# A change to a kernel

A Trainium2 kernel in raw Bass. Each change is traced through the code before it is run; then its result is given, and at the end why.

## The inputs

From the reference program:

~~~python
kernel_name = 'mk_adaln_d2_jaxref_r8_912b45'
~~~

The reference program's inputs, by name, type and shape:

~~~text
L0_attn_x: float32 [2, 2048, 128]
L0_attn_Wq: float32 [128, 128]
L0_attn_Wk: float32 [128, 128]
L0_attn_Wv: float32 [128, 128]
L0_ffn_w_gate: float32 [352, 128]
L0_ffn_w_up: float32 [352, 128]
L0_ffn_w_down: float32 [128, 352]
L0_c: float32 [2, 128]
L0_wmod: float32 [128, 768]
L1_attn_qk: float32 [128, 128]
L1_attn_ov: float32 [128, 128]
L1_ffn_gate_w: float32 [8, 128]
L1_ffn_lb_bias: float32 [8]
L1_ffn_expert_gate_w: float32 [8, 64, 128]
L1_ffn_expert_up_w: float32 [8, 64, 128]
L1_ffn_expert_down_w: float32 [8, 128, 64]
L1_ffn_shared_gate_w: float32 [128, 128]
L1_ffn_shared_up_w: float32 [128, 128]
L1_ffn_shared_down_w: float32 [128, 128]
L1_c: float32 [2, 128]
L1_wmod: float32 [128, 768]
~~~

## The kernel

This version passes the check below. Parts that the changes do not touch are left out, as marked.

~~~python
from contextlib import ExitStack
import concourse.bass as bass
import numpy as np
from concourse import mybir
P = 128
BATCH, SEQ, D = 2, 2048, 128
TILES = SEQ // P
GROUP = 4
GROUPS = TILES // GROUP
BANK = 512
INNER = 352
BLOCK = 16
EXPERTS, EI, SI = 8, 64, 128
PAIRS = EXPERTS // 2
UNITS = PAIRS + 1
# ... lines 16 to 19 left out
ROUND = 1.5 * 2.0 ** 22
TIES_DOWN = 1.0 - 2.0 ** -22
EXPONENT = 0x7F800000
ODD = V_W = P + 1
ALU = mybir.AluOpType
ACT = mybir.ActivationFunctionType
AX = mybir.AxisListType
F32, BF16, I32 = mybir.dt.float32, mybir.dt.bfloat16, mybir.dt.int32
F32R = mybir.dt.float32r
def score_chunks(layer, i):
    w = (i + 1) * P
    chunks = [(c, min(BANK, w - c)) for c in range(0, w, BANK)]
    if layer == 0 and i < TILES - 1:
# ... lines 33 to 42 stand in the diff
        for i in range(TILES):
            out[layer, i] = total
            total += lists(layer, i)
    return out, total
SCORES_BEFORE, SCORES = before(lambda l, i: len(score_chunks(l, i)))
TURNS_BEFORE, TURNS = before(lambda l, i: len(turn_chunks(l, i)))
SLOTS = 2 * TILES
FFN_LAG, DOWN_LAG = 6, 8
def group_at(slot, first):
    g, off = divmod(slot - first, GROUP)
    return g if off == 0 and 0 <= g < GROUPS else None
def early_group(slot, first):
    g, off = divmod(slot - first, 2)
    return g if off == 0 and 1 <= g < GROUPS else None
def input_turns(slot):
    firsts = (("fp4_in", FFN_LAG), ("norm2", DOWN_LAG + GROUP + 1), ("norm3", TILES + GROUP + 2))
    turns = [(kind, group_at(slot, first)) for kind, first in firsts if group_at(slot, first) is not None]
    if slot == NEXT_SLOT:
        turns.append(("next", 0))
    return turns if early_group(slot, K0_SLOT) is None else [("norm0", early_group(slot, K0_SLOT))] + turns
K0_SLOT, Q0_SLOT, V0_SLOT = -2, -1, 0
NEXT_SLOT = SLOTS - GROUP
# ... lines 65 to 73 left out
def turn_order():
    order = []
    for s in range(SLOTS):
        order += input_turns(s)
        for c in range(len(turn_chunks(*divmod(s, TILES)))):
            order.append(("probs", s, c))
            if c == 0 and ffn_tile(s, DOWN_LAG) is not None:
                order.append(("hq", s - DOWN_LAG))
    return order + [("norm3", GROUPS - 1)]
TURN_AT = {key: n + 1 for n, key in enumerate(turn_order())}
IN_TURN = len(TURN_AT)
XN_ORDER = []
for _s in range(SLOTS + 2):
    for _kind, _slot in (("norm2", NORM2_SLOT + 1), ("norm3", NORM3_SLOT + 2)):
        if group_at(_s, _slot) is not None:
            XN_ORDER.append((_kind, group_at(_s, _slot)))
XN_AT = {key: n for n, key in enumerate(XN_ORDER)}
Q_READY = 3 * GROUPS
# ... lines 92 to 98 stand in the diff
    with ctx:
        def sb(name, shape, dt=F32):
            return ctx.enter_context(nc.sbuf_tensor(name, shape, dt))
        def sem(name):
            return ctx.enter_context(nc.semaphore(name))
        x_sb = sb("x_sb", [P, BATCH * TILES, P])
        rope_cos = sb("rope_cos", [P, SEQ])
        rope_sin = sb("rope_sin", [P, SEQ])
# ... lines 107 to 113 stand in the diff
        fp4_s = sb("fp4_s", [P, 3, FP4_BLOCKS])
        ov_raw = sb("ov_raw", [P, P])
        wqT, wqrT, wkT, wkrT = (sb(n, [P, P]) for n in ("wqT", "wqrT", "wkT", "wkrT"))
        wv_g = sb("wv_g", [P, BATCH, P])
        qk_sb = sb("qk_sb", [P, P])
# ... lines 119 to 129 left out
        ident = sb("ident", [P, P])
        ident_b = sb("ident_b", [P, P], BF16)
        ones = sb("ones", [P, P])
        mask0 = sb("mask0", [P, P + 2], BF16)
        mask1 = sb("mask1", [P, P], BF16)
# ... lines 135 to 146 left out
        mod_now = sb("mod_now", [P, len(COLUMNS)])
        hT = sb("hT", [P, SEQ])
        hT_all = sb("hT_all", [P, BATCH * SEQ])
        fp4_raw, fp4_abs = hT_all[:, 0:FP4_W], hT_all[:, FP4_W:2 * FP4_W]
        q_parts, k_parts, h_parts = ([sb(f"{n}_high", [P, SEQ], F32R), sb(f"{n}_low", [P, SEQ], F32R)]
# ... lines 152 to 157 stand in the diff
        fp4_d = probs[:, 1, 0:BATCH * INNER].rearrange("p (b n) -> p b n", b=BATCH)
        silu_cb = probsT[:, 0, :].rearrange("p (n d) -> p n d", d=P)
        wmod_sb = hT_all[:, 2 * FP4_W:2 * FP4_W + 12 * P].rearrange("p (l n) -> p l n", l=2)
        up_t, low_t = hT[:, 2 * BANK:3 * BANK], hT[:, 3 * BANK:4 * BANK]
        row_max = sb("row_max", [P, 2, GROUP])
# ... lines 163 to 165 left out
        qa = sb("qa", [P, BANK])
        qp = sb("qp", [P, BANK])
        ha = sb("ha", [P, INNER])
        hp = sb("hp", [P, INNER])
        qs = sb("qs", [P, 3, BANK // BLOCK])
# ... lines 171 to 182 left out
        unselT = v_sb[:].rearrange("p t n -> p (t n)")[:, 0:SEQ].bitcast(BF16)
# ... lines 184 to 187 left out
        moe_s, moe_y = (probs[:, 0, n * 2 * BANK:(n + 1) * 2 * BANK].rearrange("p (k n) -> p k n", n=BANK)
                        for n in range(2))
        moe_h = probs[:, 1, :].rearrange("p (k n) -> p k n", n=BANK)
        moe_h_parts = [t[:].rearrange("p (k n) -> p k n", n=BANK) for t in k_parts]
        moe_in = q_parts[0][:].rearrange("p (k part n) -> p k part n", part=2, n=BANK)
        moe_w = [t[:, 0:3 * UNITS * P] for t in h_parts]
        DOWN_AT = 2 * UNITS * P
        ps = ctx.enter_context(nc.psum_tensor("ps", [P, 8 * BANK], F32))
        def bank(n, a=0, b=BANK, rows=P):
            return ps[0:rows, n * BANK + a:n * BANK + b]
        TURN, OUT_AT, GATE, UP = 4, 5, 6, 7
        DOWN = slice(2 * P, 3 * P)
# ... lines 200 to 211 left out
        zeroed = sem("zeroed")
# ... lines 213 to 222 left out
        v_proj_ready = sem("v_proj_ready")
        roped = sem("roped")
        q_ready = sem("q_ready")
        q_high = sem("q_high")
        keys_ready = sem("keys_ready")
# ... lines 228 to 233 stand in the diff
        exp_done = sem("exp_done")
        turned = sem("turned")
        copied = sem("copied")
        tanh_ready = sem("tanh_ready")
        var_ready = [sem(f"var_ready_{k}") for k in range(3)]
# ... lines 239 to 245 left out
        x_attn = sem("x_attn")
# ... lines 247 to 280 left out
        def fp4_rows(name):
            return [fp4_q[0:rows, fp4_at[name] + k * P:fp4_at[name] + (k + 1) * P] for k, rows in enumerate(K_SIZE)]
        blocks = lambda t: t.rearrange("p (k e) -> p k e", e=BLOCK)
        fp4_wide = lambda k: fp4_s[:, k, :].unsqueeze(2).to_broadcast([P, FP4_BLOCKS, BLOCK])
        SETUP_T = [[raw[:, RAW_AT["wq"], :], raw[:, RAW_AT["wk"], :], raw[0:EXPERTS, RAW_AT["gate_w"], :]],
                   [wv_s[:, b, :] for b in range(BATCH)],
                   fp4_rows("g"), fp4_rows("u")] + \
            [[fp4_d[:, b, k * P:k * P + rows] for k, rows in enumerate(K_SIZE)] for b in range(BATCH)]
        block = ctx.enter_context(nc.Block())
        @block.sync
        def _(sp):
            for l, c in enumerate((c0, c1)):
                sp.dma_start(raw[2 * l:2 * l + 2, RAW_AT["c"], :], c).then_inc(c_loaded, 16)
            for l, w in enumerate((wmod0, wmod1)):
                sp.dma_start(wmod_sb[:, l, :], w).then_inc(c_loaded, 16)
            for name, w in (("wq", wq), ("wk", wk), ("wv", wv)):
                sp.dma_start(raw[:, RAW_AT[name], :], w).then_inc(attn_w_loaded, 16)
            sp.dma_start(raw[0:EXPERTS, RAW_AT["gate_w"], :], gate_w).then_inc(attn_w_loaded, 16)
            def load_x(b, t, n, loaded):
                sp.dma_start(x_sb[:, b * TILES + t:b * TILES + t + n, :], x_view[:, b, t:t + n]).then_inc(loaded, 16)
            def load_rope(a, z, loaded):
                sp.dma_start(rope_cos[:, a:z], cos[:, a:z]).then_inc(loaded, 16)
                sp.dma_start(rope_sin[:, a:z], sin[:, a:z]).then_inc(loaded, 16)
            load_x(0, 0, TILES // 2, x_first_loaded)
            whole = INNER // P
            for name, w in (("g", w_gate), ("u", w_up)):
                at = fp4_at[name]
                sp.dma_start(fp4_raw[:, at:at + whole * P].rearrange("p (k h) -> p k h", h=P),
                             w[0:whole * P, :].rearrange("(k p) h -> p k h", p=P)).then_inc(fp4_w_loaded, 16)
                sp.dma_start(fp4_raw[0:INNER - whole * P, at + whole * P:at + (whole + 1) * P],
                             w[whole * P:, :]).then_inc(fp4_w_loaded, 16)
            sp.dma_start(fp4_raw[:, fp4_at["d"]:], w_down).then_inc(fp4_w_loaded, 16)
            load_rope(0, BANK, rope_first_loaded)
            load_x(0, TILES // 2, TILES // 2, x_loaded)
            sp.dma_start(qk_sb[:], qk).then_inc(layer1_w_loaded, 16)
            sp.dma_start(ov_raw[:], ov).then_inc(layer1_w_loaded, 16)
# ... lines 317 to 322 stand in the diff
                if n < 2:
                    sp.dma_start(moe_raw[:, at + 1:at + UNITS, :],
                                 pairs.rearrange("(q a) i h -> (a i) q h", a=2)).then_inc(moe_w_loaded, 16)
                else:
                    sp.dma_start(moe_raw[:, at + 1:at + UNITS, :].rearrange("h q (a i) -> h (q a) i", a=2),
                                 pairs.rearrange("e h i -> h e i")).then_inc(moe_w_loaded, 16)
            with sp.Fori(0, BATCH) as b:
                for g in range(GROUPS):
                    sp.wait_ge(out_ready, b * GROUPS + g + 1)
                    sp.dma_start(out_view[:, bass.ds(b * TILES + g * GROUP, GROUP), :],
                                 x_sb[:, bass.ds(b * TILES + g * GROUP, GROUP), :]).then_inc(out_stored, 16)
            sp.wait_ge(out_stored, 16 * BATCH * GROUPS)
        @block.gpsimd
        def _(pool):
            pool.memset(ident[:], 0.0).then_inc(zeroed, 1)
            for name in ("g", "u"):
                at = fp4_at[name] + (K_TILES - 1) * P
                pool.wait_ge(zeroed, 1 + (name == "u"))
                pool.memset(fp4_raw[K_SIZE[-1]:P, at:at + P], 0.0).then_inc(zeroed, 1)
            pool.wait_ge(zeroed, 3)
            pool.memset(mask0[:], 0.0).then_inc(zeroed, 1)
            pool.memset(mask1[:], 0.0).then_inc(zeroed, 1)
            pool.memset(half[:], -0.5).then_inc(zeroed, 1)
            pool.memset(ones[:], 1.0).then_inc(zeroed, 1)
            pool.memset(v_sb[:, :, P:V_W], 1.0).then_inc(zeroed, 1)
            pool.memset(unpick[:], 0.0).then_inc(zeroed, 1)
            pool.iota(priority[:], pattern=[[-1, EXPERTS]], base=EXPERTS, channel_multiplier=0,
                      allow_small_or_imprecise_dtypes=True).then_inc(zeroed, 1)
            pool.wait_ge(zeroed, 10)
            pool.affine_select(out=ident[:], in_=ident[:], compare_op=ALU.not_equal, fill=1.0, base=0,
                               pattern=[[-1, P]], channel_multiplier=1).then_inc(consts, 1)
            pool.affine_select(out=mask0[:], in_=mask0[:], compare_op=ALU.is_ge, fill=-BIG, base=1,
                               pattern=[[-1, P + 2]], channel_multiplier=1).then_inc(consts, 1)
            pool.affine_select(out=mask1[:], in_=mask1[:], compare_op=ALU.is_ge, fill=-BIG, base=0,
                               pattern=[[-1, P]], channel_multiplier=1).then_inc(consts, 1)
            uv = unpick[:].rearrange("p q (a i) -> p q a i", a=2)
            pool.affine_select(out=uv, in_=uv, compare_op=ALU.not_equal, fill=-BIG, base=0,
# ... lines 360 to 365 stand in the diff
            rsqrt_at(2, 1)
            rsqrt_at(2, 2)
            pool.wait_ge(fp4_scaled, 1)
            pool.tensor_tensor(fp4_q, fp4_q, fp4_abs, ALU.add).then_inc(fp4_rounded, 1)
            pool.wait_ge(fp4_rounded, 1)
            pool.tensor_tensor(fp4_q, fp4_q, fp4_abs, ALU.subtract).then_inc(fp4_rounded, 1)
            pool.wait_ge(fp4_rounded, 2)
            pool.tensor_tensor(blocks(fp4_q), blocks(fp4_q), fp4_wide(1), ALU.mult).then_inc(fp4_rounded, 1)
            with pool.Fori(0, BATCH) as b:
                def rsqrt(kind, n):
                    rsqrt_at(kind, b * NORM_GROUPS[kind] + n + 1)
                def modulate_1(g):
# ... lines 378 to 380 left out
                    pool.tensor_tensor(h, h, row(1), ALU.mult).then_inc(h_step, 1)
                    pool.wait_ge(h_step, b * 2 * GROUPS + 2 * g + 1)
                    pool.tensor_tensor(h, h, row(0), ALU.add).then_inc(h_step, 1)
                def hq_scaled(n):
# ... lines 385 to 387 left out
                    pool.tensor_tensor(hq[:, n % 2, :], ha[:], hp[:], ALU.add).then_inc(hq_step, 1)
# ... lines 389 to 392 left out
                    pool.tensor_tensor(blocks, blocks, qh[:, 2, :].unsqueeze(2).to_broadcast(
                        [P, INNER // BLOCK, BLOCK]), ALU.mult).then_inc(hq_ready, 1)
                def xq_scaled(g):
# ... lines 396 to 398 left out
                    pool.tensor_tensor(xq[:], qa[:], qp[:], ALU.add).then_inc(xq_step, 1)
# ... lines 400 to 403 left out
                    pool.tensor_tensor(blocks, blocks, qs[:, 2, :].unsqueeze(2).to_broadcast(
                        [P, GROUP * P // BLOCK, BLOCK]), ALU.mult).then_inc(xq_ready, 1)
                def rope_sum(g, which):
                    total = rope_t[:, 2 * which, :]
                    pool.wait_ge(roped, b * 4 * GROUPS + 4 * g + 2 * which + 2)
                    pool.tensor_tensor(total, total, rope_t[:, 2 * which + 1, :], ALU.add).then_inc(rope_summed, 1)
                def rope_low(g, which):
                    high, low = (t[:, g * BANK:(g + 1) * BANK] for t in (k_parts, q_parts)[which])
                    pool.wait_ge(rope_high, b * ROPE_SUMS + 2 * (g - 1) + which + 1)
                    pool.tensor_tensor(low, rope_t[:, 2 * which, :], high.bitcast(F32), ALU.subtract).then_inc(q_ready, 1)
                def keys_low(g):
                    cols = slice(g * BANK, (g + 1) * BANK)
                    pool.wait_ge(copied, b * IN_TURN + TURN_AT["norm2", g] + 1)
                    pool.tensor_tensor(h_parts[1][:, cols], hT[:, cols], h_parts[0][:, cols].bitcast(F32),
                                       ALU.subtract).then_inc(keys_ready, 1)
                for s in range(SLOTS):
                    at = lambda first: group_at(s, first)
# ... lines 421 to 449 left out
        def _(pe):
            pe.wait_ge(consts, 5)
            pe.wait_ge(c_loaded, 64)
            pe.transpose(bank(TURN, 0, 2 * BATCH), raw[0:2 * BATCH, RAW_AT["c"], :],
                         ident[0:2 * BATCH, 0:2 * BATCH]).then_inc(setup_pe, 1)
            pe.wait_ge(setup_act, 1)
            for n, (l, chunk) in enumerate(COLUMNS):
                mm = pe.matmul(bank(3, 2 * n, 2 * n + 2), wmod_sb[:, l, chunk * P:(chunk + 1) * P],
                               silu_c[:, 2 * l:2 * l + 2], start=True, stop=True)
            mm.then_inc(setup_pe, 1)
# ... lines 460 to 462 left out
            for b in range(BATCH):
                mm = pe.matmul(bank(2, b * P, (b + 1) * P), silu_cb[:, 2 + b, :], wmod_sb[:, 1, 2 * P:3 * P],
                               start=True, stop=True)
            mm.then_inc(setup_pe, 1)
            def turn_normed(g):
                for t in range(GROUP):
                    mm = pe.transpose(bank(TURN, t * P, (t + 1) * P), xn[:, g, t * P:(t + 1) * P], ident[:])
                mm.then_inc(turned, 1)
            def project_0(g, which):
                for dst, w in zip((GATE, UP), ((wkT, wkrT), (wqT, wqrT))[which]):
                    pe.matmul(bank(dst), w[:], hT[:, g * BANK:(g + 1) * BANK], start=True, stop=True).then_inc(proj_ready, 1)
            pe.wait_ge(attn_w_loaded, 16 * 4)
            for n, group in enumerate(SETUP_T):
                if n == 2:
# ... lines 477 to 479 left out
                    pe.wait_ge(copied, 1)
# ... lines 481 to 492 left out
                for k, src in enumerate(group):
                    mm = pe.transpose(bank(TURN + n % GROUP, k * P, k * P + src.shape[0], src.shape[1]), src,
                                      ident[0:src.shape[0], 0:src.shape[0]])
                mm.then_inc(setup_pe, 1)
            pe.wait_ge(setup_act, 1 + len(SETUP_T))
            def score_products(s, c):
                layer, i = divmod(s, TILES)
                keys = (k_parts, h_parts)[layer]
                start, width = score_chunks(layer, i)[c]
                last = c == len(score_chunks(layer, i)) - 1
                full = width // P * P
                tile = slice(i * P, (i + 1) * P)
                def products(cols, stop):
                    passes = ((0, 0), (0, 1), (1, 0))
                    for n, (q, k) in enumerate(passes):
# ... lines 508 to 521 stand in the diff
                    mm = pe.matmul(bank(UP, t * P, (t + 1) * P), hT[:, (g * GROUP + t) * P:(g * GROUP + t + 1) * P],
                                   weights[:, bass.ds(batch, 1), :].rearrange("p a n -> p (a n)"),
                                   start=True, stop=True)
                mm.then_inc(v_proj_ready, 1)
            def first_values_and_scores(b, batch):
                pe.wait_ge(roped, (b + 1) * 4 * GROUPS + 4)
# ... lines 528 to 532 left out
            with pe.Fori(0, BATCH) as b:
                def bank_free(key):
                    pe.wait_ge(copied, b * IN_TURN + TURN_AT[key])
                def out_of_bank(key):
                    pe.wait_ge(copied, b * IN_TURN + TURN_AT[key] + 1)
                def turn_group(key):
                    kind, g = key
                    if kind == "fp4_in":
                        pe.wait_ge(xq_ready, b * GROUPS + g + 1)
                        bank_free(key)
                        for t in range(GROUP):
                            mm = pe.transpose(bank(TURN, t * P, (t + 1) * P), xq[:, t * P:(t + 1) * P], ident[:])
                        mm.then_inc(turned, 1)
# ... lines 546 to 554 left out
                def project_0_in(s):
                    k, q, v = (early_group(s, first) for first in (K0_SLOT, Q0_SLOT, V0_SLOT))
# ... lines 557 to 561 left out
                    if k is not None:
                        out_of_bank(("norm0", k))
                        pe.wait_ge(v_ready, b * 2 * GROUPS + k)
# ... lines 565 to 577 left out
                def scores(s, c):
                    layer, i = divmod(s, TILES)
                    done = min(c, len(score_chunks(*divmod(s - 1, TILES))) - 1)
                    pe.wait_ge(exp_done, b * SCORES + SCORES_BEFORE[divmod(s - 1, TILES)] + done + 1)
                    if i % GROUP == 0 and c == 0:
                        pe.wait_ge(q_ready, b * Q_READY + (2 * GROUPS + i // GROUP + 1 if layer else 2 * (i // GROUP) + 2))
                        if layer:
                            pe.wait_ge(keys_ready, b * GROUPS + i // GROUP + 1)
                    if layer == 0 and i % GROUP == GROUP - 1 and i + 1 < TILES and c == 0:
                        pe.wait_ge(q_ready, b * Q_READY + 2 * (i // GROUP) + 3)
                    score_products(s, c)
# ... lines 589 to 601 stand in the diff
                        pe.wait_ge(x_attn, b * SLOTS + s)
                    if s > DOWN_LAG:
                        pe.wait_ge(x_ffn, b * TILES + min(s - DOWN_LAG, TILES))
                def values(s, c):
                    layer, i = divmod(s, TILES)
                    out_of_bank(("probs", s, c))
# ... lines 608 to 619 stand in the diff
                    g, t = divmod(n, GROUP)
                    if t == 0:
                        out_of_bank(("fp4_in", g))
                    if n >= 1:
                        pe.wait_ge(gu_used, b * TILES + n)
                    if v1_group(n + FFN_LAG) is not None:
                        pe.wait_ge(v_ready, b * 2 * GROUPS + GROUPS + v1_group(n + FFN_LAG) + 1)
# ... lines 627 to 631 left out
                    if early_group(s, V0_SLOT) is not None:
                        pe.wait_ge(v_ready, b * 2 * GROUPS + early_group(s, V0_SLOT) + 1)
# ... lines 634 to 639 left out
                def turn_hq(n):
                    pe.wait_ge(hq_ready, b * TILES + n + 1)
                    bank_free(("hq", n))
                    for k, size in enumerate(K_SIZE):
                        mm = pe.transpose(bank(TURN, k * P, (k + 1) * P, size),
                                          hq[:, n % 2, k * P:k * P + size], ident[:])
                    mm.then_inc(turned, 1)
                def down(n):
                    out_of_bank(("hq", n))
                    outputs_read(n + DOWN_LAG)
                    for k, size in enumerate(K_SIZE):
                        mm = pe.matmul(bank(OUT_AT, DOWN.start, DOWN.stop), hqT[0:size, k * P:(k + 1) * P],
                                       w_dg[0:size, bass.ds(b, 1), k, :].rearrange("p a n -> p (a n)"),
                                       start=(k == 0), stop=(k == K_TILES - 1))
                    mm.then_inc(down_ready, 1)
                def project_1(s):
# ... lines 656 to 659 left out
                    if g is not None:
                        pe.matmul(bank(GATE), qk_sb[:], hT[:, g * BANK:(g + 1) * BANK],
# ... lines 662 to 666 left out
                def logits(g):
# ... lines 668 to 672 left out
                    if g < 3:
                        pe.wait_ge(v_ready, b * 2 * GROUPS + GROUPS + min(g + 3, GROUPS))
                    for t in range(GROUP):
                        mm = pe.matmul(bank(UP, t * EXPERTS, (t + 1) * EXPERTS), hT_group[:, t * P:(t + 1) * P],
                                       router_T[:], start=True, stop=True)
                    mm.then_inc(logits_ready, 1)
                for s in range(SLOTS):
# ... lines 680 to 706 left out
                pe.wait_ge(v_ready, (b + 1) * 2 * GROUPS + 1)
# ... lines 708 to 710 left out
            pe.wait_ge(copied, BATCH * IN_TURN + 1)
            for n in range(3 * UNITS):
                mm = pe.transpose(bank(4 + n // GROUP, n % GROUP * P, (n % GROUP + 1) * P), moe_raw[:, n, :], ident[:])
            mm.then_inc(moe_w_turned, 1)
            pe.wait_ge(unsel_ready, 1)
            for t in range(BATCH * TILES):
                half_bank = bank(t // 8, (t % 8) * EI, (t % 8 + 1) * EI).bitcast(BF16)
                mm = pe.transpose(half_bank, unsel[:, t, :], ident_b[:])
                if t % TILES == TILES - 1:
                    mm.then_inc(unsel_turned, 1)
# ... lines 721 to 723 left out
            with pe.Fori(0, BATCH) as b:
                def moe_gate_up(n):
                    g, u = divmod(n, UNITS)
                    pair = 2 * (n % 2)
                    if n >= 2:
                        pe.wait_ge(moe_product, b * UNITS * GROUPS + n - 1)
# ... lines 730 to 744 left out
                def moe_out(n):
                    g, u = divmod(n, UNITS)
                    pe.wait_ge(moe_h_ready, b * UNITS * GROUPS + n + 1)
# ... lines 748 to 750 left out
                    three_passes(bank(6), DOWN_AT + u * P, high, low, u == 0, u == UNITS - 1).then_inc(moe_down, 1)
                def turn_y(g):
# ... lines 753 to 755 left out
                    for t in range(GROUP):
                        mm = pe.transpose(bank(TURN + g % 2, t * P, (t + 1) * P), moe_y[:, g % 2, t * P:(t + 1) * P],
                                          ident[:])
                    mm.then_inc(moe_turned, 1)
# ... lines 760 to 772 left out
        def _(act):
            act.wait_ge(setup_pe, 1)
            act.activation(silu_c[:], bank(TURN, 0, 2 * BATCH), ACT.Silu).then_inc(setup_act, 1)
            def turned_group(n):
                act.wait_ge(setup_pe, n + 4)
                return bank(TURN + n % GROUP)
            src = turned_group(0)
            for n, (plain, rot) in enumerate(((wqT, wqrT), (wkT, wkrT))):
                cols = src[:, n * P:(n + 1) * P]
                act.activation(plain[:], cols, ACT.Copy)
                from_pairs, to_pairs = (t.rearrange("p (i two) -> p i two", two=2) for t in (cols, rot[:]))
                act.activation(to_pairs[:, :, 0], from_pairs[:, :, 1], ACT.Copy, scale=-1.0)
                act.activation(to_pairs[:, :, 1], from_pairs[:, :, 0], ACT.Copy)
            act.activation(router_T[:], src[:, 2 * P:2 * P + EXPERTS], ACT.Copy).then_inc(setup_act, 1)
            act.activation(wv_g[:].rearrange("p b n -> p (b n)"), turned_group(1)[:, 0:BATCH * P],
                           ACT.Copy).then_inc(setup_act, 1)
            act.wait_ge(turned, 1)
            act.activation(hT[:, 0:BANK], bank(TURN), ACT.Identity, scale=mod_col[:, 0, 1:2],
                           bias=mod_col[:, 0, 0:1]).then_inc(copied, 1)
            act.wait_ge(fp4_rounded, 3)
            for b in range(BATCH):
                act.activation(fp4_d[:, b, :], fp4_q[:, fp4_at["d"]:], ACT.Copy,
                               scale=mod_col[:, b, GB0:GB0 + 1]).then_inc(fp4_gated, 1)
            for n in range(2):
                act.activation(w_guT[:, n * INNER:(n + 1) * INNER], turned_group(2 + n)[:, 0:INNER],
                               ACT.Copy).then_inc(setup_act, 1)
            for b in range(BATCH):
                src = turned_group(4 + b).rearrange("p (k n) -> p k n", n=P)
                act.activation(w_dg[:, b, 0:K_TILES - 1, :], src[:, 0:K_TILES - 1, :], ACT.Copy)
                act.activation(w_dg[0:K_SIZE[-1], b, K_TILES - 1, :], src[0:K_SIZE[-1], K_TILES - 1, :],
                               ACT.Copy).then_inc(setup_act, 1)
            def put_v_at(g, n):
                act.wait_ge(v_proj_ready, n + 1)
                act.activation(v_sb[:, g * GROUP:(g + 1) * GROUP, 0:P],
                               bank(UP).rearrange("p (t d) -> p t d", d=P), ACT.Copy).then_inc(v_ready, 1)
            def first_exp(b):
                start, width = score_chunks(0, 0)[0]
                act.wait_ge(max_ready, (b + 1) * SLOTS + 1)
                act.activation(probs[:, 0, start:start + width], ps[:, start:start + width], ACT.Exp,
# ... lines 812 to 814 left out
            with act.Fori(0, BATCH) as b:
                def filled(key):
                    act.wait_ge(turned, b * IN_TURN + TURN_AT[key] + 1)
                def copy_group(key):
                    kind, g = key
                    filled(key)
                    if kind == "fp4_in":
                        act.activation(xqT[:], bank(TURN), ACT.Copy).then_inc(copied, 1)
# ... lines 823 to 826 left out
                    cols = slice(g * BANK, (g + 1) * BANK)
                    if kind == "norm2":
                        act.activation(h_parts[0][:, cols], bank(TURN), ACT.Identity, **args)
                    if kind != "norm3":
                        act.activation(hT[:, cols], bank(TURN), ACT.Identity, **args).then_inc(copied, 1)
                        return
                    if g:
# ... lines 834 to 839 stand in the diff
                    if early_group(s, V0_SLOT) is not None:
                        put_v(early_group(s, V0_SLOT), early_group(s, V0_SLOT))
                    if g is not None:
                        act.wait_ge(proj_ready, b * 5 * GROUPS + 4 * GROUPS + g + 1)
                        act.activation(q_parts[0][:, g * BANK:(g + 1) * BANK], bank(GATE), ACT.Copy,
                                       scale=float(D) ** -0.5).then_inc(q_high, 1)
                    if v is not None:
                        put_v(v, GROUPS + v)
                def exp(s, c):
                    start, width = score_chunks(*divmod(s, TILES))[c]
                    if c == 0:
                        act.wait_ge(max_ready, b * SLOTS + s + 1)
                        if s >= 2:
                            last = len(turn_chunks(*divmod(s - 2, TILES))) - 1
                            act.wait_ge(turned, b * IN_TURN + TURN_AT["probs", s - 2, last] + 1)
                    width = min(width, SEQ - start)
                    act.activation(probs[:, s % 2, start:start + width], ps[:, start:start + width], ACT.Exp,
# ... lines 857 to 862 left out
                def copy_hq(n):
                    filled(("hq", n))
                    act.activation(hqT[:, 0:2 * P], bank(TURN, 0, 2 * P), ACT.Copy)
                    act.activation(hqT[0:K_SIZE[2], 2 * P:3 * P], bank(TURN, 2 * P, 3 * P, K_SIZE[2]),
                                   ACT.Copy).then_inc(copied, 1)
                def copy_probs(s, c):
                    layer, i = divmod(s, TILES)
                    n = TURNS_BEFORE[layer, i] + c
                    filled(("probs", s, c))
# ... lines 872 to 885 stand in the diff
                                   ACT.Copy).then_inc(rope_high, 1)
                act.activation(mod_now[:], mod_col[:, bass.ds(b, 1), :].rearrange("p a n -> p (a n)"), ACT.Copy)
                act.activation(mod_next[:], mod_col[:, bass.ds(BATCH - 1 - b, 1), :].rearrange("p a n -> p (a n)"),
                               ACT.Copy).then_inc(setup_act, 1)
                act.wait_ge(setup_act, b + 1 + 1 + len(SETUP_T))
                for s in range(SLOTS):
# ... lines 892 to 916 left out
                act.wait_ge(copied, b * IN_TURN + IN_TURN + 1)
# ... lines 918 to 920 left out
            act.activation(moe_w[0][:, 0:DOWN_AT + P], ps[:, 4 * BANK:4 * BANK + DOWN_AT + P],
                           ACT.Copy).then_inc(moe_w_ready, 1)
            for n in range(BATCH):
                act.wait_ge(unsel_turned, n + 1)
                act.activation(unselT[:, n * SEQ:(n + 1) * SEQ], ps[:, n * SEQ // 2:(n + 1) * SEQ // 2].bitcast(BF16),
                               ACT.Copy).then_inc(unselT_ready, 1)
            with act.Fori(0, BATCH) as b:
                N = UNITS * GROUPS
                def put_y(g):
                    act.wait_ge(moe_down, b * N + (g + 1) * UNITS)
                    if g >= 2:
                        act.wait_ge(moe_turned, b * GROUPS + g - 1)
                    act.activation(moe_y[:, g % 2, :], bank(6), ACT.Copy, scale=gb_now[:, 0:1]).then_inc(moe_y_ready, 1)
# ... lines 934 to 939 left out
                act.activation(gb_now[:], mod_col[:, bass.ds(b, 1), GB1:GB1 + 1].rearrange("p a n -> p (a n)"),
                               ACT.Copy).then_inc(gb_ready, 1)
                act.wait_ge(gb_ready, b + 1)
                for n in range(N):
# ... lines 944 to 948 left out
                    act.activation(moe_h_parts[0][:, n % MOE_DEPTH, :], moe_h[:, n % MOE_DEPTH, :],
                                   ACT.Copy).then_inc(moe_h_high, 1)
# ... lines 951 to 954 left out
        def _(dve):
            steps = [0]
            def link(ins):
                steps[0] += 1
                ins.then_inc(dve_step, 1)
                dve.wait_ge(dve_step, steps[0])
            dve.wait_ge(setup_act, 1)
            dve.wait_ge(zeroed, 10)
            for n in range(2 * BATCH):
                last = dve.tensor_scalar(silu_cb[:, n, :], ones[:], silu_c[:, n:n + 1], None, ALU.mult)
            last.then_inc(setup_dve, 1)
# ... lines 966 to 975 left out
            def send_statistics(kind, link):
                carry_wait()
                for k in range(GROUP):
                    ins = dve.bn_aggr(mv[:, kind, k, :], bn[:, kind, k, :])
                link(ins)
                dve.tensor_scalar(veps[:, kind, :], mv[:, kind, :, 1], LN_EPS, None, ALU.add).then_inc(var_ready[kind], 1)
            def first_tile(batch, t):
                return x_sb[:, bass.ds(batch * TILES + t, 1), :].rearrange("p t d -> p (t d)")
            def first_statistics(batch, g, link):
                for t in range(GROUP):
                    ins = dve.bn_stats(bn[:, 2, t, :], first_tile(batch, g * GROUP + t))
                link(ins)
                send_statistics(2, link)
            def first_normalise(b, batch, g):
                dve.wait_ge(rstd_ready[2], (b + 1) * GROUPS + g + 1)
                for t in range(GROUP):
                    ins = dve.tensor_scalar(xn[:, g, t * P:(t + 1) * P], first_tile(batch, g * GROUP + t), mv[:, 2, t, 0:1],
                                            rstd[:, 2, t:t + 1], ALU.subtract, ALU.mult)
                ins.then_inc(xn0_ready, 1)
            def first_rotate(b, which, link):
                high, low = (t[:, 0:BANK] for t in (k_parts, q_parts)[which])
                total = rope_t[:, 2 * which, :]
                for n in range(2):
                    dve.wait_ge(proj_ready, (b + 1) * 5 * GROUPS + 2 * which + n + 1)
                    dve.tensor_tensor(rope_t[:, 2 * which + n, :], bank((GATE, UP)[n]),
                                      (rope_cos, rope_sin)[n][:, 0:BANK], ALU.mult).then_inc(roped, 1)
# ... lines 1002 to 1014 left out
            for b in range(BATCH):
                last = dve.tensor_scalar(wv_s[:, b, :], raw[:, RAW_AT["wv"], :], mod_col[:, b, GA0:GA0 + 1], None,
                                         ALU.mult)
            last.then_inc(setup_dve, 1)
# ... lines 1019 to 1028 left out
            dve.tensor_scalar(fp4_abs, fp4_abs, 1.0, ROUND, ALU.max, ALU.mult).then_inc(fp4_scaled, 1)
# ... lines 1030 to 1044 left out
            def first_maximum(b):
                start, width = score_chunks(0, 0)[0]
# ... lines 1047 to 1051 left out
            with dve.Fori(0, BATCH) as b:
                count = [0]
                def link(ins):
                    count[0] += 1
                    ins.then_inc(dve_step, 1)
                    dve.wait_ge(dve_step, b * STEPS_PER_BATCH + setup_steps + count[0])
                def x_tile(t, n=1):
                    return x_sb[:, bass.ds(b * TILES + t, n), :].rearrange("p t d -> p (t d)")
                def statistics(kind, tiles):
                    for t in tiles:
                        ins = dve.bn_stats(bn[:, kind, t % GROUP, :], x_tile(t))
                    if t % GROUP == GROUP - 1:
                        link(ins)
                        send_statistics(kind, link)
                def normalise(kind, n, g):
                    dve.wait_ge(rstd_ready[kind], b * NORM_GROUPS[kind] + n + 1)
                    for t in range(GROUP):
                        ins = dve.tensor_scalar(xn[:, g, t * P:(t + 1) * P], x_tile(g * GROUP + t), mv[:, kind, t, 0:1],
                                                rstd[:, kind, t:t + 1], ALU.subtract, ALU.mult)
                    return ins
                def normalise_in_slot(s):
                    at = lambda first: group_at(s, first + 1)
# ... lines 1074 to 1081 left out
                def rotate(g, which, banks):
                    cols = slice(g * BANK, (g + 1) * BANK)
                    if g >= 1:
                        dve.wait_ge(q_ready, b * Q_READY + 2 * g - 1 + which)
                    for n in range(2):
                        dve.wait_ge(proj_ready, b * 5 * GROUPS + 4 * g + 2 * which + n + 1)
                        dve.tensor_tensor(rope_t[:, 2 * which + n, :], bank(banks[n]),
                                          (rope_cos, rope_sin)[n][:, cols], ALU.mult).then_inc(roped, 1)
                def norm_0_statistics(g):
                    statistics(2, range(g * GROUP, (g + 1) * GROUP))
                def maximum(s, c):
                    chunks = score_chunks(*divmod(s, TILES))
                    start, width = chunks[c]
                    dve.wait_ge(scores_ready, b * SCORES + SCORES_BEFORE[divmod(s, TILES)] + c + 1)
                    single = len(chunks) == 1
# ... lines 1097 to 1099 left out
                    ins = dve.tensor_reduce(dst, ps[:, start:start + width], AX.X, ALU.max, negate=single)
                    if single:
                        ins.then_inc(max_ready, 1)
                    else:
                        ins.then_inc(max_part, 1)
                        if c == len(chunks) - 1:
                            dve.wait_ge(max_part, b * MAX_PARTS + parts_before[divmod(s, TILES)] + len(chunks))
                            dve.tensor_reduce(neg_max[:, s % 2:s % 2 + 1], row_max[:, s % 2, 0:len(chunks)], AX.X,
                                              ALU.max, negate=True).then_inc(max_ready, 1)
                def finish(s):
# ... lines 1110 to 1115 stand in the diff
                    if ffn_tile(s, DOWN_LAG) is not None:
                        add_down(s - DOWN_LAG)
                    dve.wait_ge(x_attn, b * SLOTS + s + 1)
                    carry_wait()
                    statistics(0, [i])
                    if ffn_tile(s, DOWN_LAG) is not None:
                        statistics(1, [s - DOWN_LAG])
                def quantise(a, m, src, n_blocks, scales, last_wait):
# ... lines 1124 to 1127 left out
                    link(dve.tensor_scalar(scales[:, 2, :], scales[:, 0, :], 1.0 / 6.0, 1e-12, ALU.mult, ALU.max))
                    link(dve.reciprocal(scales[:, 1, :], scales[:, 2, :]))
                    link(dve.scalar_tensor_tensor(
                        out=by_block(a), in0=by_block(src), scalar=TIES_DOWN,
                        in1=scales[:, 1, :].unsqueeze(2).to_broadcast([P, n_blocks, BLOCK]), op0=ALU.mult, op1=ALU.mult))
                    link(dve.tensor_scalar(m.bitcast(I32), a.bitcast(I32), EXPONENT, None,
                                           ALU.bitwise_and))
                    last = dve.tensor_scalar(m, m, 1.0, ROUND, ALU.max, ALU.mult)
                    return last
# ... lines 1137 to 1142 left out
                def combine(n):
                    dve.wait_ge(tanh_ready, b * TILES + n + 1)
                    link(dve.scalar_tensor_tensor(out=silu_g[:, n % 2, :], in0=silu_g[:, n % 2, :], scalar=1.0,
                                                  in1=bank(GATE, 0, INNER), op0=ALU.add, op1=ALU.mult))
                    dve.scalar_tensor_tensor(out=silu_g[:, n % 2, :], in0=silu_g[:, n % 2, :], scalar=0.5,
                                             in1=bank(UP, 0, INNER), op0=ALU.mult, op1=ALU.mult).then_inc(gu_used, 1)
# ... lines 1149 to 1154 left out
                def add_down(n):
                    dve.wait_ge(down_ready, b * TILES + n + 1)
                    dve.tensor_tensor(x_tile(n), x_tile(n), bank(OUT_AT, DOWN.start, DOWN.stop),
                                      ALU.add).then_inc(x_ffn, 1)
                    dve.wait_ge(x_ffn, b * TILES + n + 1)
                def take_logits(g):
                    dve.wait_ge(copied, b * IN_TURN + TURN_AT["norm3", g] + 1)
                    dve.tensor_copy(hT_all[:, bass.ds(b * SEQ + g * BANK, BANK)], hT_group[:])
                    dve.wait_ge(logits_ready, b * GROUPS + g + 1)
                    dve.tensor_tensor(logits_sb[:, bass.ds(b * TILES + g * GROUP, GROUP), :], bank(UP, 0, GROUP * EXPERTS).rearrange(
                        "p (t e) -> p t e", e=EXPERTS), lb_row[:].unsqueeze(1).to_broadcast([P, GROUP, EXPERTS]),
                                      ALU.add).then_inc(logits_sum, 1)
                def q_low(g):
                    cols = slice(g * BANK, (g + 1) * BANK)
                    dve.wait_ge(q_high, b * GROUPS + g + 1)
                    dve.scalar_tensor_tensor(out=q_parts[1][:, cols], in0=bank(GATE), scalar=float(D) ** -0.5,
                                             in1=q_parts[0][:, cols].bitcast(F32), op0=ALU.mult,
                                             op1=ALU.subtract).then_inc(q_ready, 1)
                link(dve.tensor_copy(mod_row_now[:], mod_row[:, bass.ds(b, 1), :, :].rearrange("p a k n -> p (a k) n")))
                for s in range(SLOTS):
                    following = len(score_chunks(*divmod(s + 1, TILES))) if s + 1 < SLOTS else 0
# ... lines 1176 to 1209 left out
            def link(ins):
                steps[0] += 1
                ins.then_inc(dve_step, 1)
                dve.wait_ge(dve_step, steps[0])
# ... lines 1214 to 1217 left out
            scores, key, first, second, rest, weight = rt
# ... lines 1219 to 1225 left out
            def split_input(b, g):
# ... lines 1227 to 1229 left out
                if g >= 2:
                    dve.wait_ge(moe_gu_ready, b * UNITS * GROUPS + (g - 1) * UNITS)
# ... lines 1232 to 1240 left out
            dve.tensor_scalar(unsel[:, :, 0:EXPERTS], key, -1.0, 1.0, ALU.mult, ALU.add).then_inc(unsel_ready, 1)
# ... lines 1242 to 1253 left out
            dve.tensor_reduce(totals[:, EXPERTS:2 * EXPERTS], key.rearrange("p t e -> p e t"), AX.X,
                              ALU.add).then_inc(totals_ready, 1)
# ... lines 1256 to 1275 left out
            with dve.Fori(0, BATCH) as b:
# ... lines 1277 to 1282 left out
                def add_y(g):
                    dve.wait_ge(moe_turned, b * GROUPS + g + 1)
                    tiles = x_sb[:, bass.ds(b * TILES + g * GROUP, GROUP), :].rearrange("p t d -> p (t d)")
                    dve.tensor_tensor(tiles, tiles, bank(TURN + g % 2), ALU.add).then_inc(out_ready, 1)
                for n in range(N):
# ... lines 1288 to 1290 left out
                    dve.tensor_tensor(moe_h[:, n % MOE_DEPTH, :], moe_s[:, n % 2, :], bank(2 * (n % 2) + 1),
                                      ALU.mult).then_inc(moe_product, 1)
# ... lines 1293 to 1312 left out
def kernel(**inputs):
# ... lines 1314 to 1317 left out
    for name in _INS:
        a = np.ascontiguousarray(inputs[name])
        arrays[f"in_{name}"] = a
        args.append(nc.dram_tensor(f"in_{name}", a.shape, mybir.dt.from_np(a.dtype), kind="ExternalInput").ap())
    tables = []
    for name, a in zip(("cos", "sin"), rope_tables()):
        arrays[f"table_{name}"] = a
        tables.append(nc.dram_tensor(f"table_{name}", a.shape, F32, kind="ExternalInput").ap())
# ... lines 1326 to 1329 left out
~~~

## The check

Each version is built for the chip and then run in the instruction-level simulator with its race detector on. The run must end, and the outputs must be finite and agree with the reference within bounds. A version can fail by a data race, a semaphore race, a deadlock, NaN or inf, wrong values, a read of memory that it has not written, or a refusal by the build. The simulator fills memory that was never written with NaN and refuses most reads of bytes that still belong to an earlier tile.

## Change 1, to the kernel above

~~~diff
--- before.py
+++ after.py
@@ -33,10 +33,10 @@
         chunks[-1] = (chunks[-1][0], chunks[-1][1] + 1)
     return chunks
 def turn_chunks(layer, i):
-    tiles = [(j, P) for j in range(i + 1)]
-    if layer == 0 and i < TILES - 1:
-        tiles.append((i + 1, 1))
+    tiles = list(range(i + 1))
     return [tiles[c:c + GROUP] for c in range(0, len(tiles), GROUP)]
+def looks_ahead(layer, i):
+    return layer == 0 and i < TILES - 1
 def before(lists):
     total, out = 0, {}
     for layer in range(2):
@@ -92,7 +92,7 @@
 ROPE_SUMS = 2 * (GROUPS - 1)
 NORM_GROUPS = (2 * GROUPS, GROUPS, GROUPS)
 parts_before, MAX_PARTS = before(lambda l, i: len(score_chunks(l, i)) if len(score_chunks(l, i)) > 1 else 0)
-STEPS_PER_BATCH = 185
+STEPS_PER_BATCH = 200
 def build(nc, x, cos, sin, wq, wk, wv, w_gate, w_up, w_down, c0, wmod0, qk, ov, gate_w, lb_bias,
           e_gate, e_up, e_down, s_gate, s_up, s_down, c1, wmod1, out):
     ctx = ExitStack()
@@ -107,7 +107,8 @@
         RAW = ["c", "wq", "wk", "wv", "gate_w"]
         raw = sb("raw", [P, len(RAW), P])
         RAW_AT = {name: n for n, name in enumerate(RAW)}
-        moe_raw = sb("moe_raw", [P, 3 * UNITS, P])
+        late = sb("late", [P, TILES * V_W])
+        moe_raw = late[:, 0:3 * UNITS * P].rearrange("p (n d) -> p n d", d=P)
         wv_s = sb("wv_s", [P, BATCH, P])
         FP4_W = 2 * K_TILES * P + INNER
         FP4_BLOCKS = FP4_W // BLOCK
@@ -152,6 +153,8 @@
                                      for n in ("q", "k", "h"))
         rope_t = sb("rope_t", [P, 4, BANK])
         v_sb = sb("v_sb", [P, TILES, V_W])
+        EDGE = slice(P - 32, P)
+        v_edge = late[:].rearrange("p (t n) -> p t n", n=V_W)
         probs = sb("probs", [P, 2, SEQ])
         probsT = sb("probsT", [P, 4, BANK])
         fp4_q = probs[:, 0, 0:FP4_W]
@@ -228,6 +231,7 @@
         rope_summed = sem("rope_summed")
         rope_high = sem("rope_high")
         v_ready = sem("v_ready")
+        v_edge_loaded = sem("v_edge_loaded")
         scores_ready = sem("scores_ready")
         max_part = sem("max_part")
         max_ready = sem("max_ready")
@@ -317,6 +321,18 @@
             sp.dma_start(lb_row[:], lb_bias.partition_broadcast(P)).then_inc(layer1_w_loaded, 16)
             load_rope(BANK, SEQ, rope_loaded)
             load_x(1, 0, TILES, x_loaded)
+            def edge_rows(g):
+                tiles = slice(g * GROUP, (g + 1) * GROUP)
+                sp.dma_start(v_edge[P - 1:P, tiles, :], v_sb[0:1, tiles, :]).then_inc(v_edge_loaded, 16)
+            sp.wait_ge(zeroed, 11)
+            for b in range(BATCH):
+                for g in range(GROUPS):
+                    sp.wait_ge(v_ready, b * 2 * GROUPS + g + 1)
+                    if b and g == 0:
+                        sp.wait_ge(x_attn, b * SLOTS)
+                    edge_rows(g)
+            sp.wait_ge(v_edge_loaded, BATCH * 16 * GROUPS)
+            sp.wait_ge(x_attn, (BATCH - 1) * SLOTS + TILES)
             for n, (shared, pairs) in enumerate(((s_gate, e_gate), (s_up, e_up), (s_down, e_down))):
                 at = n * UNITS
                 sp.dma_start(moe_raw[:, at, :], shared).then_inc(moe_w_loaded, 16)
@@ -360,6 +376,7 @@
                                pattern=[[-2, PAIRS], [-1, 2], [0, EI]], channel_multiplier=1).then_inc(consts, 1)
             pool.wait_ge(consts, 4)
             pool.tensor_copy(ident_b[:], ident[:]).then_inc(consts, 1)
+            pool.memset(late[:], 0.0).then_inc(zeroed, 1)
             def rsqrt_at(kind, n):
                 pool.wait_ge(var_ready[kind], n)
                 pool.tensor_tensor(rstd[:, kind, :], veps[:, kind, :], half[:], ALU.pow).then_inc(rstd_ready[kind], 1)
@@ -508,14 +525,16 @@
                         mm = pe.matmul(ps[:, cols], q_parts[q][:, tile], keys[k][:, cols],
                                        start=(n == 0), stop=(stop and n == len(passes) - 1))
                     return mm
-                mm = products(slice(start, start + full), not last)
+                beyond = 2 if width > full else 0
+                within = beyond if full < BANK else 0
+                mm = products(slice(start, start + full + within), not last)
                 if last:
-                    mm = pe.matmul(ps[:, start + full - P:start + full], ident_b[:],
-                                   (mask0, mask1)[layer][:, 0:P], start=False, stop=True)
-                    if width > full:
-                        beyond = slice(start + full, start + full + 2)
-                        products(beyond, False)
-                        mm = pe.matmul(ps[:, beyond], ident_b[:], mask0[:, P:P + 2], start=False, stop=True)
+                    mm = pe.matmul(ps[:, start + full - P:start + full + within], ident_b[:],
+                                   (mask0, mask1)[layer][:, 0:P + within], start=False, stop=True)
+                    if beyond > within:
+                        next_bank = slice(start + full, start + full + beyond)
+                        products(next_bank, False)
+                        mm = pe.matmul(ps[:, next_bank], ident_b[:], mask0[:, P:P + beyond], start=False, stop=True)
                 mm.then_inc(scores_ready, 1)
             def project_v_of(batch, g, weights):
                 for t in range(GROUP):
@@ -589,13 +608,12 @@
                 def turn_probs(s, c):
                     layer, i = divmod(s, TILES)
                     first, chunk = c * BANK, turn_chunks(layer, i)[c]
-                    last = first + sum(size for _, size in chunk)
+                    last = first + len(chunk) * P
                     need = max(k for k, (at, w) in enumerate(score_chunks(layer, i)) if at < last)
                     pe.wait_ge(exp_done, b * SCORES + SCORES_BEFORE[layer, i] + need + 1)
                     bank_free(("probs", s, c))
-                    for k, (j, size) in enumerate(chunk):
-                        mm = pe.transpose(bank(TURN, k * P, (k + 1) * P, size),
-                                          probs[:, s % 2, j * P:j * P + size], ident[:])
+                    for k, j in enumerate(chunk):
+                        mm = pe.transpose(bank(TURN, k * P, (k + 1) * P), probs[:, s % 2, j * P:(j + 1) * P], ident[:])
                     mm.then_inc(turned, 1)
                 def outputs_read(s):
                     if s >= 1:
@@ -608,12 +626,11 @@
                     chunks = turn_chunks(layer, i)
                     if c == 0:
                         outputs_read(s)
-                        pe.wait_ge(v_ready, b * 2 * GROUPS + (GROUPS + i // GROUP if layer else
-                                                              min((i + 1) // GROUP, GROUPS - 1)) + 1)
-                    for k, (j, size) in enumerate(chunks[c]):
+                        pe.wait_ge(v_ready, b * 2 * GROUPS + (GROUPS if layer else 0) + i // GROUP + 1)
+                    for k, j in enumerate(chunks[c]):
                         n = TURNS_BEFORE[layer, i] + c
-                        mm = pe.matmul(bank(OUT_AT, 0, V_W), probsT[0:size, n % 4, k * P:(k + 1) * P],
-                                       v_sb[0:size, j, :], start=(c == 0 and k == 0),
+                        mm = pe.matmul(bank(OUT_AT, 0, V_W), probsT[:, n % 4, k * P:(k + 1) * P],
+                                       v_sb[:, j, :], start=(c == 0 and k == 0),
                                        stop=(c == len(chunks) - 1 and k == len(chunks[c]) - 1))
                     mm.then_inc(pv_done, 1)
                 def gate_up(n):
@@ -834,6 +851,8 @@
                         act.wait_ge(logits_sum, b * GROUPS + g)
                     act.activation(hT_group[:], bank(TURN), ACT.Identity, **args).then_inc(copied, 1)
                 def put_v(g, n):
+                    if n >= GROUPS:
+                        act.wait_ge(v_edge_loaded, b * 16 * GROUPS + 16 * (g + 1))
                     put_v_at(g, b * 2 * GROUPS + n)
                 def put_projected(s):
                     g, v = group_at(s, Q1_SLOT), v1_group(s)
@@ -872,14 +891,8 @@
                     if n >= 4:
                         act.wait_ge(pv_done, b * TURNS + n - 3)
                     chunk = turn_chunks(layer, i)[c]
-                    full = sum(P for _, size in chunk if size == P)
-                    ins = None
-                    if full:
-                        ins = act.activation(probsT[:, n % 4, 0:full], bank(TURN, 0, full), ACT.Copy)
-                    if chunk[-1][1] == 1:
-                        ins = act.activation(probsT[0:1, n % 4, full:full + P], bank(TURN, full, full + P, 1),
-                                             ACT.Copy)
-                    ins.then_inc(copied, 1)
+                    full = len(chunk) * P
+                    act.activation(probsT[:, n % 4, 0:full], bank(TURN, 0, full), ACT.Copy).then_inc(copied, 1)
                 def round_rope(g, which):
                     act.wait_ge(rope_summed, b * ROPE_SUMS + 2 * (g - 1) + which + 1)
                     act.activation((k_parts, q_parts)[which][0][:, g * BANK:(g + 1) * BANK], rope_t[:, 2 * which, :],
@@ -1110,6 +1123,13 @@
                     layer, i = divmod(s, TILES)
                     dve.wait_ge(pv_done, b * TURNS + TURNS_BEFORE[layer, i] + len(turn_chunks(layer, i)))
                     acc = bank(OUT_AT, 0, V_W)
+                    if looks_ahead(layer, i):
+                        if (i + 1) % GROUP == 0 or i == 0:
+                            dve.wait_ge(v_edge_loaded, b * 16 * GROUPS + 16 * ((i + 1) // GROUP + 1))
+                        edge = acc[EDGE, :]
+                        link(dve.scalar_tensor_tensor(out=edge, in0=v_edge[EDGE, i + 1, :],
+                                                      scalar=probs[EDGE, s % 2, (i + 1) * P:(i + 1) * P + 1],
+                                                      in1=edge, op0=ALU.mult, op1=ALU.add))
                     link(dve.reciprocal(rsum[:, s % 2:s % 2 + 1], acc[:, P:V_W]))
                     dve.scalar_tensor_tensor(out=x_tile(i), in0=acc[:, 0:P], scalar=rsum[:, s % 2:s % 2 + 1],
                                              in1=x_tile(i), op0=ALU.mult, op1=ALU.add).then_inc(x_attn, 1)
~~~

### Trace

1. The diff, in order.
- `turn_chunks` drops the one-column tile, and `looks_ahead` is new.
- `STEPS_PER_BATCH` goes from 185 to 200.
- `late` is `[P, 2064]`, with `moe_raw` and `v_edge` as views of it. `EDGE` is partitions 96..127.
- Semaphore `v_edge_loaded` is new.
- SP gets `edge_rows`: eight DMAs of `v_sb[0:1, tiles, :]` to partition 127, placed before the MoE weight loads.
- Pool gets a memset of `late`, which raises `zeroed` to 11.
- `score_products` merges the two extra columns into the main product when they fit the bank.
- `turn_probs`, `values` and `copy_probs` lose the size-1 case, and the `v_ready` wait in `values` is lower.
- `put_v` waits on `v_edge_loaded` when `n >= GROUPS`.
- `finish` adds one VectorE operation on bank 5, partitions 96..127.

2. Step count. `looks_ahead` holds for layer 0, i = 0..14, which gives 15 new `link` calls per batch. 185 + 15 = 200, so the constant agrees.

3. Chunks. Layer 0 at i=3 had 5 entries in two chunks and now has 4 in one. i=7 goes from 3 chunks to 2, and i=11 from 4 to 3. `TURN_AT`, `TURNS_BEFORE` and `TURNS` are derived from the same function. `TURNS` is 40 + 40 = 80. `copy_probs` writes `0:full` on all partitions, and `values` reads exactly those `len(chunk)` tiles. No printed count is stale.

4. Scores.
- i=0: width 129, full 128, beyond 2, within 2. The products cover 0:130 and the mask matmul covers 0:130 with `mask0[:, 0:130]`.
- i=6: the last chunk starts at 512 with width 385 and full 384. The columns end at 898, inside bank 1, and the mask covers 768:898.
- i=3: width 513, full 512, within 0. The separate product goes to 512:514 in bank 1 with `mask0[:, 128:130]`.
- i=15 has no extra column.
- Does a product straddle a bank? Within is nonzero only when full is at most 384, so it does not.
- In those cases keys up to (i+1)*128+1 lie in the group already awaited.

5. Arithmetic of the edge. `mask0` keeps columns up to p+1, so column 128 is live only on row 127. Rows 96..126 have probability 0 there and `v_edge` rows of 0.0 from the memset. Row 127 receives row 0 of the next V tile, including the ones column, so the denominator also gets its share. The values are right if the DMA has landed.

6. Legality. `in0` is SBUF from partition 96, the scalar is SBUF from 96, and `in1` and the output are PSUM fp32 from 96. There is one PSUM tensor input and a 4-byte output. The DMAs read and write SBUF only. `late` adds 144 floats (576 bytes) per partition over the old `moe_raw`; the full total cannot be formed.

7. Reads of `probs` in `finish`. The column (i+1)*128 is written by the exp of the last chunk. `need` picks that chunk since its start is below (i+1)*128, so `exp_done`, `turned` and `pv_done` order it before VectorE. Does exp(s+2) overwrite it too soon? That exp needs `max_ready` for s+2. The slot loop that places `maximum` is left out, though `following` names s+1, which puts the maximum of s+2 after `finish(s)`; the link also awaits the edge read. No fault is visible.

8. Bank 5. The new write follows the `pv_done` wait, is followed by a link, and precedes `x_attn`. PE's next `values` or `down` passes `outputs_read`. The placement of `down` is left out, but the reciprocal reads the same bank at the same point.

9. Life of `late`. Pool awaits `zeroed` 10 before the memset (ident, two tails and seven more make 10), so the memset is number 11, and SP awaits 11. For b=1, SP awaits `x_attn` 32 before rewriting. The MoE loads follow `v_edge_loaded` 128 and `x_attn` 48, past the last edge read at i=14. `v_sb` group g is overwritten in layer 1 only after `b*64 + 16*(g+1)`. These orders are present.

10. Deadlock? `early_group(s, 0)` gives V groups 1, 2, 3 in slots 2, 4, 6. `finish` needs them at i=3, 7, 11. The DMA trails `v_ready` without needing a later `x_attn`, apart from b=1 g=0, which needs the end of batch 0. No cycle appears.

11. Can each wait on `v_edge_loaded` be met only by the DMA it names? SP runs `sp.wait_ge(v_ready, b * 2 * GROUPS + g + 1)` and then `edge_rows(g)`; nothing awaits the previous edge DMA before the next is issued.
- Batch 0, i=0: the wait is 16. Group 1 is projected in slot 2, after `values(1)` has needed `x_attn` 1, so DMA 1 most likely starts after this wait.
- i=7: the wait is 16*(8//4+1) = 48, meaning DMAs 0, 1 and 2. DMA 2 is issued from V group 2 in slot 4, and DMA 3 from V group 3 in slot 6. VectorE reaches the 48 wait in slot 7, when DMA 3 may already be in flight.
- DMA 2 has nothing that makes it complete before DMA 3 is issued. The last VectorE wait before this was 32 at i=3.

12. Does one SP queue order the two? The Trainium skill's DMA page states that completion is not FIFO per issuing engine, and that two in-flight DMAs sharing a semaphore let the later one's increments fill the earlier one's count. With 32 from DMAs 0 and 1, part of DMA 2 plus part of DMA 3 reaches 48. VectorE may then read `v_edge[127, 8, :]` before it has landed. The same holds in batch 1 at 112.

13. Does the surrounding code rely on intermediate counts? `c_loaded` is awaited at its full 64, `attn_w_loaded` at its full 64 and `out_stored` at its total; early x and rope loads have semaphores of their own. Some load waits are left out, but the visible style avoids what the new wait does.

14. Weighing. Counts, values, reuse of `late` and operand rules hold as far as printed. The riskiest new access is the edge read at i=7, guarded by the ambiguous count of 48. It depends on two unordered DMAs sharing one semaphore on every schedule in which slot 6 precedes slot 7's finish. The expected first failure is a semaphore race. The doubt is whether the detector treats one queue as ordered.

Verdict before the run: it fails with a semaphore race (chance of passing: 37 in 100).

### Result

The version failed with a semaphore race.

~~~text
SemaphoreRace: SP (I-81) increments semaphore 130:v_edge_loaded from 32 to 48 and is not ordered after DVE (I-5232)'s wait for it >= 32, which can be met by SP (I-79) (incremented it to 32) and also by this update: on hardware the wait may pass after either.
~~~

## Trying a fix

Step 11 found it: no edge DMA awaits its predecessor. The message catches it one group earlier: I-79 is group 1's DMA (to 32), I-81 group 2's (to 48), and VectorE's wait for 32 is the one at i=3, not 48 at i=7.

~~~diff
--- before.py
+++ after.py
@@ -332,5 +332,5 @@
                         sp.wait_ge(x_attn, b * SLOTS)
                     edge_rows(g)
-            sp.wait_ge(v_edge_loaded, BATCH * 16 * GROUPS)
+                    sp.wait_ge(v_edge_loaded, 16 * (b * GROUPS + g + 1))
             sp.wait_ge(x_attn, (BATCH - 1) * SLOTS + TILES)
             for n, (shared, pairs) in enumerate(((s_gate, e_gate), (s_up, e_up), (s_down, e_down))):
~~~

SP now awaits each full count, 16 to 128, before issuing the next edge DMA, so every later increment follows those that any VectorE or ScalarE wait counted. The last wait is still 128. No cycle is added, since each new wait needs only a DMA already issued. The remaining risk is a fault hidden behind this one, such as a bank order in the left-out slot loop or a numerical miss. Chance of passing: 79 in 100.

The patched version passed the check.

The run confirms that the race on `v_edge_loaded` is gone and that no other fault shows in this check; the patched version was not run on a chip. The patch cures the fault: each edge DMA is issued only after all earlier ones have counted in full. The last pass still awaits 128, so the removed wait is kept in effect. Given up is any overlap between edge DMAs. No other printed place needs mending. The sentence of the try that no edge DMA awaits its predecessor is too wide: within a batch SP awaits no edge count before the patch, but `sp.wait_ge(x_attn, b * SLOTS)` already puts batch 1's first edge DMA after VectorE's wait for 64 in batch 0.

## Why change 1 failed

For a wait for at least a count of equal DMA increments, as here, an increment that it did not count is safe only if ordered after the wait or after the increments that it counted. The Trainium skill's DMA page gives the reason: completion is not FIFO per issuing engine, and DMAs in flight on one semaphore can fill each other's counts. Before the change no DMA copied V rows; `values` read `v_sb` itself behind `v_ready`. A chip could read partition 127 of `v_edge` before it lands, if two DMAs overlap there (not run).

The trace in hindsight. Steps 11 and 12 decided it, and their rule holds: one queue gives no completion order, and by the message the group 2 DMA's increment is ordered neither after VectorE's wait for 32 nor after the group 1 DMA's count. The sentence of step 11 that nothing awaits the previous edge DMA before the next is issued is too wide, since batch 1's first edge DMA follows `x_attn` 32. Steps 11 and 14 placed the expected failure at the 48 wait of i=7, while the message names the 32 wait. Step 11 mentioned the 32 only in passing and did not test it against the group 2 DMA; whether the 48 wait would also be reported is not run. Slot timing in steps 7, 8 and 11 rested partly on left-out lines. Step 9 took the waits of `put_v` as orders without asking step 11's question of them: before the patch a count of 32 or 48 alone did not show that DMA 1 or DMA 2 had landed. The result settles the doubt in step 14: the checker does not treat one SP queue as ordered completion. The patched version's pass agrees with this.

To carry over. When a change raises one semaphore several times and a consumer waits for an intermediate count, check for each such count that every increment it does not count is ordered either after the wait or after the increments that it counts. Either order is enough, and issuing DMAs from one queue gives neither. Start with the first intermediate count.
